# A change to a kernel

A Trainium2 kernel in Tile. Each change is traced through the code before it is run; then its result is given, and at the end why.

## The inputs

The reference program's inputs, by name, type and shape:

~~~text
x: float32 [32, 128, 128]
ctx_1024: float32 [32, 128, 128]
L0_attn_ddlerp_w: float32 [128, 128]
L0_attn_mix_r: float32 [128]
L0_attn_mix_k: float32 [128]
L0_attn_mix_v: float32 [128]
L0_attn_mix_g: float32 [128]
L0_attn_mix_w: float32 [128]
L0_attn_r_w: float32 [128, 128]
L0_attn_k_w: float32 [128, 128]
L0_attn_v_w: float32 [128, 128]
L0_attn_g_w: float32 [128, 128]
L0_attn_w_w: float32 [128, 128]
L0_attn_out_w: float32 [128, 128]
L0_attn_gn_weight: float32 [128]
L0_attn_gn_bias: float32 [128]
L0_xattn_wq_w: float32 [128, 1024]
L0_xattn_wq_b: float32 [1024]
L0_xattn_wk_w: float32 [128, 1024]
L0_xattn_wk_b: float32 [1024]
L0_xattn_wv_w: float32 [128, 1024]
L0_xattn_wv_b: float32 [1024]
L0_xattn_mk: float32 [1, 128, 1024]
L0_xattn_mv: float32 [1, 128, 1024]
L0_xattn_wo_w: float32 [1024, 128]
L0_xattn_wo_b: float32 [128]
L0_ffn_router_w: float32 [8, 128]
L0_ffn_w1: float32 [8, 512, 128]
L0_ffn_b1: float32 [8, 512]
L0_ffn_w2: float32 [8, 128, 512]
L0_ffn_b2: float32 [8, 128]
L1_attn_mask: int32 [2, 256]
L1_attn_Wq: float32 [128, 128]
L1_attn_Wk: float32 [128, 128]
L1_attn_Wv: float32 [128, 128]
L1_attn_gq: float32 [8]
L1_attn_bq: float32 [8]
L1_attn_gk: float32 [8]
L1_attn_bk: float32 [8]
L1_attn_Wo: float32 [128, 128]
L1_attn_bo: float32 [128]
L1_xattn_W_proj: float32 [128, 128]
L1_xattn_b_proj: float32 [128]
L1_ffn_weight: float32 [128, 128]
L1_ffn_bias: float32 [128]
L1_ffn_delta_w: float32 [128, 4]
L1_ffn_delta_act: float32 [1]
~~~

## The kernel

This version passes the check below.

~~~python
import math
from contextlib import ExitStack
import numpy as np
import concourse.bass as bass
import concourse.tile as tile
from concourse import mybir
from concourse._compat import with_exitstack
from concourse.masks import make_identity
F32 = mybir.dt.float32
BF16 = mybir.dt.bfloat16
I32 = mybir.dt.int32
AF = mybir.ActivationFunctionType
ALU = mybir.AluOpType
AX = mybir.AxisListType
PSUM = bass.MemoryType.PSUM
P = 128
NB, T, D = 32, 128, 128
GB = 4
NG = NB // GB
GT = GB * T
H, DH = 16, 8
XH, XD = 16, 64
E, FF = 8, 512
NF = FF // P
NEG = -1e30
LN_EPS = 1e-5
GN_EPS = 0.00064
WINDOW = 64
COLS = {}
for _name, _n in (("mix_r", 1), ("mix_k", 1), ("mix_v", 1), ("mix_g", 1), ("mix_w", 1),
                  ("gn_w", 1), ("gn_b", 1), ("bq", 8), ("bk", 8), ("b1", E * NF),
                  ("gq", 1), ("lbq", 1), ("gk", 1), ("lbk", 1)):
    _at = sum(n for _, n in COLS.values())
    COLS[_name] = (_at, _n)
NCOL = sum(n for _, n in COLS.values())
ROWS = {}
for _name, _n in (("bv", XH * XD), ("wo_b", D), ("bo", D), ("b_proj", D), ("f_b", D), ("d_act", 1)):
    _at = sum(n for _, n in ROWS.values())
    ROWS[_name] = (_at, _n)
NROW = sum(n for _, n in ROWS.values())
RW_DD, RW_K, RW_G, RW_W, RW_OUT, RW_R, RW_V = 0, 1, 2, 3, 4, 5, 5 + DH
NRW = 5 + 2 * DH
@with_exitstack
def decoder_kernel(ctx: ExitStack, tc: tile.TileContext, a: dict, out: bass.AP):
    nc = tc.nc
    vec, act, pool, pe, sync = nc.vector, nc.scalar, nc.gpsimd, nc.tensor, nc.sync
    const = ctx.enter_context(tc.tile_pool(name="const", bufs=1))
    small = ctx.enter_context(tc.tile_pool(name="small", bufs=3))
    work = ctx.enter_context(tc.tile_pool(name="work", bufs=2))
    ps_big = ctx.enter_context(tc.tile_pool(name="ps_big", bufs=2, space=PSUM))
    ps_sm = ctx.enter_context(tc.tile_pool(name="ps_sm", bufs=4, space=PSUM))
    def big(name):
        return ps_big.tile([P, 2, 512], F32, tag="big", name=name)
    def bank(shape, name):
        return ps_sm.tile(shape, F32, tag="sm", name=name)
    def load(name, shape, src):
        t = const.tile(shape, F32, tag=name, name=name)
        sync.dma_start(out=t, in_=src)
        return t
    x = []
    xv = a["x"].rearrange("b t d -> t b d")
    ov = out.rearrange("b t d -> t b d")
    for g in range(NG):
        xg = const.tile([P, GB, D], F32, tag=f"x{g}", name=f"x{g}")
        x.append(xg)
    def load_x(g):
        sync.dma_start(out=x[g], in_=xv[:, g * GB : (g + 1) * GB, :])
    load_x(0)
    layer0 = ExitStack()
    rw_pool = layer0.enter_context(tc.tile_pool(name="rw", bufs=2))
    rw = rw_pool.tile([P, NRW, D], F32, tag="rw", bufs=1, name="rw")
    sync.dma_start(out=rw, in_=a["rw"])
    cols = load("cols", [P, NCOL], a["cols"])
    for g in range(1, NG):
        load_x(g)
    rows = load("rows", [P, NROW], a["rows"].partition_broadcast(P))
    wq = load("wq", [P, XH * XD], a["wq"])
    wk = load("wk", [P, XH * XD], a["wk"])
    wv = load("wv", [P, XH * XD], a["wv"])
    mkT = load("mkT", [P, 8, T], a["mkT"].rearrange("(c p) m -> p c m", p=P))
    mvx = const.tile([P, XH, XD + 1], F32, tag="mvx", name="mvx")
    sync.dma_start(out=mvx[:, :, 0:XD], in_=a["mv"].rearrange("p (h d) -> p h d", d=XD))
    pool.memset(mvx[:, :, XD : XD + 1], 1.0)
    wo = load("wo", [P, 8, D], a["wo"].rearrange("(c p) n -> p c n", p=P))
    rwt = load("rwt", [P, E], a["routerT"])
    b2 = load("b2", [E, D], a["b2"])
    w1 = load("w1", [P, E * FF], a["w1T"])
    w2 = load("w2", [P, NF, E * D], a["w2T"].rearrange("(f p) n -> p f n", p=P))
    wqkv = load("wqkv", [P, 3 * D], a["wqkvT"])
    wproj = load("wproj", [P, 2, D], a["woT"].rearrange("(c p) n -> p c n", p=P))
    fw = load("fw", [P, D], a["fw"])
    fdw = load("fdw", [P, 4], a["fdw"])
    def col(name, i=0):
        at, n = COLS[name]
        assert i < n
        return cols[:, at + i : at + i + 1]
    def row(name):
        at, n = ROWS[name]
        return rows[:, at : at + n]
    ident = const.tile([P, P], F32, tag="ident", name="ident")
    make_identity(nc, ident)
    ident16 = const.tile([P, P], BF16, tag="ident16", name="ident16")
    vec.tensor_copy(ident16, ident)
    hm = const.tile([P, H], F32, tag="hm", name="hm")
    pool.memset(hm, 1.0)
    pool.affine_select(out=hm, in_=hm, pattern=[[-DH, H]], compare_op=ALU.is_ge, fill=0.0,
                       base=0, channel_multiplier=1)
    pool.affine_select(out=hm, in_=hm, pattern=[[DH, H]], compare_op=ALU.is_ge, fill=0.0,
                       base=DH - 1, channel_multiplier=-1)
    gmean = const.tile([P, H], F32, tag="gmean", name="gmean")
    vec.tensor_scalar_mul(gmean, hm, 1.0 / DH)
    hms = const.tile([P, H], F32, tag="hms", name="hms")
    vec.tensor_scalar_mul(hms, hm, 1.0 / math.sqrt(DH))
    center = const.tile([P, H, DH], F32, tag="center", name="center")
    vec.scalar_tensor_tensor(out=center, in0=hm.unsqueeze(2).to_broadcast([P, H, DH]),
                             scalar=-1.0 / DH, in1=ident.rearrange("p (h d) -> p h d", d=DH),
                             op0=ALU.mult, op1=ALU.add)
    causal = const.tile([P, T], BF16, tag="causal", name="causal")
    pool.memset(causal, 0.0)
    pool.affine_select(out=causal, in_=causal, pattern=[[-1, T]], compare_op=ALU.is_ge, fill=NEG,
                       base=0, channel_multiplier=1)
    band = const.tile([P, T], BF16, tag="band", name="band")
    pool.memset(band, 0.0)
    pool.affine_select(out=band, in_=band, pattern=[[-1, T]], compare_op=ALU.is_ge, fill=NEG,
                       base=WINDOW, channel_multiplier=1)
    pool.affine_select(out=band, in_=band, pattern=[[1, T]], compare_op=ALU.is_ge, fill=NEG,
                       base=WINDOW, channel_multiplier=-1)
    mhalf = const.tile([P, P], F32, tag="mhalf", name="mhalf")
    pool.memset(mhalf, -0.5)
    rank = const.tile([P, 1, E], F32, tag="rank", name="rank")
    pool.iota(rank, pattern=[[-1, E]], base=E, channel_multiplier=0,
              allow_small_or_imprecise_dtypes=True)
    def bc(ap, n):
        return ap.unsqueeze(len(ap.shape)).to_broadcast([*ap.shape, n])
    def layernorm(g, tag):
        st = small.tile([P, GB, 6], F32, tag="ln_st", name=f"{tag}_st{g}")
        mvar = small.tile([P, GB, 2], F32, tag="ln_mv", name=f"{tag}_mv{g}")
        for i in range(GB):
            vec.bn_stats(st[:, i], x[g][:, i])
            vec.bn_aggr(mvar[:, i], st[:, i])
        ve = small.tile([P, GB], F32, tag="ln_ve", name=f"{tag}_ve{g}")
        vec.tensor_scalar_add(ve, mvar[:, :, 1], LN_EPS)
        rstd = small.tile([P, GB], F32, tag="ln_rstd", name=f"{tag}_rstd{g}")
        pool.tensor_tensor(rstd, ve, mhalf[:, 0:GB], ALU.pow)
        xn = work.tile([P, GB, D], F32, tag="xn", name=f"{tag}_xn{g}")
        for i in range(GB):
            vec.tensor_scalar(xn[:, i], x[g][:, i], mvar[:, i, 0:1], rstd[:, i : i + 1],
                              ALU.subtract, ALU.mult)
        return xn
    def transposed(src, name):
        ps = bank([P, GB, T], name)
        for i in range(GB):
            pe.transpose(ps[:, i], src[:, i], ident)
        return ps
    def layernorm_T(g, tag):
        ps = transposed(layernorm(g, tag), f"{tag}_xnp{g}")
        xnT = work.tile([P, GB, T], F32, tag="xnT", name=f"{tag}_xnT{g}")
        act.copy(xnT, ps)
        return xnT
    def residual(g, y_ps):
        vec.tensor_add(x[g], x[g], y_ps)
    def add_bias(g, name):
        pool.tensor_add(x[g], x[g], row(name).unsqueeze(1).to_broadcast([P, GB, D]))
    def rwkv(g, wp):
        xp = wp.tile([P, GB, T + 1], F32, tag="xp", name=f"xp{g}")
        pool.memset(xp[:, :, 0:1], 0.0)
        ps = transposed(layernorm(g, "rw"), f"rw_xnp{g}")
        act.copy(xp[:, :, 1 : T + 1], ps)
        xc, xs = xp[:, :, 1 : T + 1], xp[:, :, 0:T]
        def w(i):
            return rw[:, i, :]
        def flat(t):
            return t.rearrange("p b t -> p (b t)")
        dd_ps = bank([P, GB, T], f"dd_ps{g}")
        pe.matmul(dd_ps, w(RW_DD), xs, start=True, stop=True)
        dd = wp.tile([P, GB, T], F32, tag="dd", name=f"dd{g}")
        act.activation(dd, dd_ps, AF.Tanh)
        act.activation(dd, dd, AF.Sigmoid)
        dx = wp.tile([P, GB, T], F32, tag="dx", name=f"dx{g}")
        pool.tensor_sub(dx, xc, xs)
        la = wp.tile([P, GB, T], F32, tag="la", name=f"la{g}")
        lb = wp.tile([P, GB, T], F32, tag="lb", name=f"lb{g}")
        vec.tensor_mul(dd, dd, dx)
        pool.tensor_add(la, xs, dd)
        pool.tensor_sub(lb, dx, dd)
        def lerp(mix):
            t = wp.tile([P, GB, T], F32, tag="lerp", bufs=6, name=f"l_{mix}{g}")
            vec.scalar_tensor_tensor(out=t, in0=lb, scalar=col(mix), in1=la,
                                     op0=ALU.mult, op1=ALU.add)
            return t
        lk, lw = lerp("mix_k"), lerp("mix_w")
        k_ps = bank([P, GB, T], f"k_ps{g}")
        pe.matmul(k_ps, w(RW_K), lk, start=True, stop=True)
        k_sb = wp.tile([P, GB, T], F32, tag="k_sb", name=f"k_sb{g}")
        act.copy(k_sb, k_ps)
        w_ps = bank([P, GB, T], f"w_ps{g}")
        pe.matmul(w_ps, w(RW_W), lw, start=True, stop=True)
        dec = wp.tile([P, GB, T], F32, tag="dec", name=f"dec{g}")
        act.activation(dec, w_ps, AF.Sigmoid)
        pool.tensor_scalar(dec, dec, math.exp(-0.5), 1.0, ALU.mult, ALU.mult)
        pool.memset(dec[:, :, 0:1], 0.0)
        lr, lv, lg = lerp("mix_r"), lerp("mix_v"), lerp("mix_g")
        g_ps = bank([P, GB, T], f"g_ps{g}")
        pe.matmul(g_ps, w(RW_G), lg, start=True, stop=True)
        gate = wp.tile([P, GB, T], F32, tag="gate", name=f"gate{g}")
        act.activation(gate, g_ps, AF.Sigmoid)
        vec.tensor_mul(gate, gate, g_ps)
        cen_ps = bank([P, GB, T], f"cen_ps{g}")
        for j in range(DH):
            vr = big(f"vr{g}_{j}")
            pe.matmul(vr[:, 0], w(RW_V + j), lv, start=True, stop=True)
            pe.matmul(vr[:, 1], w(RW_R + j), lr, start=True, stop=True)
            u = wp.tile([P, GT], F32, tag="u", name=f"u{g}_{j}")
            vec.tensor_mul(u, flat(k_sb), vr[:, 0])
            s = wp.tile([P, GT], F32, tag="s", name=f"s{g}_{j}")
            vec.tensor_tensor_scan(s, flat(dec), u, 0.0, ALU.mult, ALU.add)
            o = wp.tile([P, GT], F32, tag="o", name=f"o{g}_{j}")
            vec.tensor_mul(o, s, vr[:, 1])
            pe.matmul(flat(cen_ps), center.rearrange("p h d -> p (h d)"), o,
                      start=(j == 0), stop=(j == DH - 1))
        cen = wp.tile([P, GB, T], F32, tag="cen", name=f"cen{g}")
        act.copy(cen, cen_ps)
        sq = wp.tile([P, GB, T], F32, tag="sq", name=f"sq{g}")
        act.activation(sq, cen_ps, AF.Square)
        var_ps = bank([P, GB, H], f"var_ps{g}")
        for b in range(GB):
            pe.matmul(var_ps[:, b], sq[:, b], gmean, start=True, stop=True)
        ve = small.tile([P, GB, H], F32, tag="gn_ve", name=f"gn_ve{g}")
        vec.tensor_scalar_add(ve, var_ps, GN_EPS)
        rstd = small.tile([P, GB, H], F32, tag="gn_rstd", name=f"gn_rstd{g}")
        pool.tensor_tensor(rstd, ve, mhalf[:, 0 : GB * H].rearrange("p (b h) -> p b h", b=GB), ALU.pow)
        rexp = wp.tile([P, GB, H, DH], F32, tag="rexp", name=f"rexp{g}")
        pool.tensor_copy(rexp, bc(rstd, DH))
        rs_ps = bank([P, GB, T], f"rs_ps{g}")
        for b in range(GB):
            pe.transpose(rs_ps[:, b], rexp[:, b].rearrange("p h d -> p (h d)"), ident)
        vec.tensor_mul(cen, cen, rs_ps)
        pool.tensor_scalar(cen, cen, col("gn_w"), col("gn_b"), ALU.mult, ALU.add)
        pool.tensor_mul(cen, cen, gate)
        y_ps = bank([P, GB, D], f"rw_y{g}")
        for b in range(GB):
            pe.matmul(y_ps[:, b], cen[:, b], w(RW_OUT), start=True, stop=True)
        residual(g, y_ps)
    def load_ctxT(g):
        t = work.tile([P, GB, T], F32, tag="ctxT", name=f"ctxT{g}")
        sync.dma_start(out=t, in_=a["ctxT"][:, g * GT : (g + 1) * GT].rearrange("p (b t) -> p b t", t=T))
        return t
    def xattn0(g, wp):
        cT = load_ctxT(g)
        xnT = layernorm_T(g, "xa")
        add_bias(g, "wo_b")
        qT, kT = [], []
        for c in range(8):
            q_ps = bank([P, GB, T], f"xq_ps{g}_{c}")
            pe.matmul(q_ps, wq[:, c * P : (c + 1) * P], xnT, start=True, stop=True)
            t = wp.tile([P, GB, T], F32, tag="xqT", bufs=12, name=f"xqT{g}_{c}")
            vec.tensor_scalar(t, q_ps, col("bq", c), 1.0 / math.sqrt(XD), ALU.add, ALU.mult)
            qT.append(t)
            k_ps = bank([P, GB, T], f"xk_ps{g}_{c}")
            pe.matmul(k_ps, wk[:, c * P : (c + 1) * P], cT, start=True, stop=True)
            t = wp.tile([P, GB, T], F32, tag="xkT", bufs=12, name=f"xkT{g}_{c}")
            act.activation(t, k_ps, AF.Identity, bias=col("bk", c))
            kT.append(t)
        y_ps = None
        for b in range(GB):
            n = f"{g}_{b}"
            vx = wp.tile([P, XH, XD + 1], F32, tag="vx", name=f"vx{n}")
            pool.memset(vx[:, :, XD : XD + 1], 1.0)
            v_ps = big(f"v_ps{n}")
            for j in range(2):
                pe.matmul(v_ps[:, j], cT[:, b], wv[:, j * 512 : (j + 1) * 512], start=True, stop=True)
            vec.tensor_add(vx[:, :, 0:XD], v_ps.rearrange("p j (h d) -> p (j h) d", d=XD),
                           row("bv").rearrange("p (h d) -> p h d", d=XD))
            o_sb = wp.tile([P, XH, XD], F32, tag="o_sb", name=f"xo{n}")
            for q4 in range(4):
                m = f"{n}_{q4}"
                sc = big(f"sc{m}")
                for pp in range(2):
                    for par in range(2):
                        r = slice(par * XD, (par + 1) * XD)
                        c = 2 * q4 + pp
                        at = pp * 2 * T
                        pe.matmul(sc[:, par, at : at + T], qT[c][r, b], kT[c][r, b],
                                  start=True, stop=True)
                        pe.matmul(sc[:, par, at + T : at + 2 * T], qT[c][r, b], mkT[r, c],
                                  start=True, stop=True)
                nm = small.tile([P, 2, 2], F32, tag="nm", name=f"nm{m}")
                vec.tensor_reduce(nm, sc.rearrange("p j (c k) -> p j c k", k=2 * T), AX.X, ALU.max,
                                  negate=True)
                e = wp.tile([P, 2, 2, 2, T], F32, tag="e", name=f"e{m}")
                for par in range(2):
                    for pp in range(2):
                        act.activation(e[:, pp, par], sc[:, par, pp * 2 * T : (pp + 1) * 2 * T]
                                       .rearrange("p (c k) -> p c k", k=T),
                                       AF.Exp, bias=nm[:, par, pp : pp + 1])
                eT = wp.tile([P, 4, 2, T], F32, tag="eT", name=f"eT{m}")
                for pp in range(2):
                    tr = bank([P, 2, 2, T], f"tr{m}_{pp}")
                    for par in range(2):
                        for c in range(2):
                            pe.transpose(tr[:, par, c], e[:, pp, par, c], ident)
                    (act.copy if pp else vec.tensor_copy)(eT[:, 2 * pp : 2 * pp + 2], tr)
                av = bank([P, 4, XD + 1], f"av{m}")
                for i in range(4):
                    pe.matmul(av[:, i], eT[:, i, 0], vx[:, 4 * q4 + i], start=True, stop=False)
                    pe.matmul(av[:, i], eT[:, i, 1], mvx[:, 4 * q4 + i], start=False, stop=True)
                rs = small.tile([P, 4], F32, tag="xrs", name=f"xrs{m}")
                vec.reciprocal(rs, av[:, :, XD])
                vec.tensor_mul(o_sb[:, 4 * q4 : 4 * q4 + 4], av[:, :, 0:XD], bc(rs, XD))
            oT = wp.tile([P, 8, T], F32, tag="oT", name=f"xoT{n}")
            of = o_sb.rearrange("p h d -> p (h d)")
            for half in range(2):
                tr = bank([P, 4, T], f"otr{n}_{half}")
                for i in range(4):
                    c = half * 4 + i
                    pe.transpose(tr[:, i], of[:, c * P : (c + 1) * P], ident)
                (act.copy if half else vec.tensor_copy)(oT[:, half * 4 : half * 4 + 4], tr)
            y_ps = bank([P, D], f"xy{n}")
            for c in range(8):
                pe.matmul(y_ps, oT[:, c], wo[:, c], start=(c == 0), stop=(c == 7))
            vec.tensor_add(x[g][:, b], x[g][:, b], y_ps)
    def moe(g, wp):
        xnT = layernorm_T(g, "moe")
        lg_ps = bank([P, GB, E], f"lg_ps{g}")
        for b in range(GB):
            pe.matmul(lg_ps[:, b], xnT[:, b], rwt, start=True, stop=True)
        def st(shape, tag):
            return small.tile(shape, F32, tag=tag, name=f"{tag}{g}")
        lg = st([P, GB, E], "lg")
        vec.tensor_copy(lg, lg_ps)
        def first_max(src, i):
            m = st([P, GB], f"m{i}")
            vec.tensor_reduce(m, src, AX.X, ALU.max)
            hot = st([P, GB, E], f"hot{i}")
            vec.tensor_tensor(hot, src, bc(m, E), ALU.is_equal)
            vec.tensor_mul(hot, hot, rank.to_broadcast([P, GB, E]))
            km = st([P, GB], f"km{i}")
            vec.tensor_reduce(km, hot, AX.X, ALU.max)
            vec.tensor_tensor(hot, hot, bc(km, E), ALU.is_equal)
            return m, hot
        m1, hot1 = first_max(lg, 1)
        rest = st([P, GB, E], "rest")
        vec.scalar_tensor_tensor(out=rest, in0=hot1, scalar=-3e38, in1=lg, op0=ALU.mult, op1=ALU.add)
        m2, hot2 = first_max(rest, 2)
        th = st([P, GB], "th")
        vec.tensor_sub(th, m1, m2)
        act.activation(th, th, AF.Tanh, scale=0.5)
        wa, wb = st([P, GB], "wa"), st([P, GB], "wb")
        vec.tensor_scalar(wa, th, 0.5, 0.5, ALU.mult, ALU.add)
        vec.tensor_scalar(wb, th, -0.5, 0.5, ALU.mult, ALU.add)
        wg = st([P, GB, E], "wg")
        vec.tensor_mul(hot1, hot1, bc(wa, E))
        vec.tensor_mul(hot2, hot2, bc(wb, E))
        vec.tensor_add(wg, hot1, hot2)
        wgT_ps = bank([E, GB, T], f"wgT_ps{g}")
        for b in range(GB):
            pe.transpose(wgT_ps[:, b], wg[:, b], ident)
        wgT = small.tile([E, GB, T], F32, tag="wgT", name=f"wgT{g}")
        act.copy(wgT, wgT_ps)
        b_ps = bank([P, GB, D], f"b2_ps{g}")
        for b in range(GB):
            pe.matmul(b_ps[:, b], wgT[:, b], b2, start=True, stop=True)
        residual(g, b_ps)
        for e in range(E):
            hT = wp.tile([P, NF, GB, T], F32, tag="hT", name=f"hT{g}_{e}")
            for f2 in range(NF // 2):
                h_ps = big(f"h_ps{g}_{e}_{f2}")
                for i in range(2):
                    f = 2 * f2 + i
                    pe.matmul(h_ps[:, i], w1[:, e * FF + f * P : e * FF + (f + 1) * P], xnT,
                              start=True, stop=True)
                    act.activation(hT[:, f].rearrange("p b t -> p (b t)"), h_ps[:, i], AF.Gelu,
                                   bias=col("b1", e * NF + f))
            y_ps = bank([P, GB, D], f"moe_y{g}_{e}")
            for b in range(GB):
                for f in range(NF):
                    pe.matmul(y_ps[:, b], hT[:, f, b], w2[:, f, e * D : (e + 1) * D],
                              start=(f == 0), stop=(f == NF - 1))
            for b in range(GB):
                vec.scalar_tensor_tensor(out=x[g][:, b], in0=y_ps[:, b], scalar=wg[:, b, e : e + 1],
                                         in1=x[g][:, b], op0=ALU.mult, op1=ALU.add)
    def attn16(g, tag, wp, qT, kT, headmask, vx, mask, w_out):
        o_sb = wp.tile([P, GB, H, DH], F32, tag="o16", name=f"{tag}_o{g}")
        for b in range(GB):
            n = f"{tag}{g}_{b}"
            km = wp.tile([P, H, T], F32, tag="km", name=f"km{n}")
            pool.tensor_mul(km, kT[:, b].unsqueeze(1).to_broadcast([P, H, T]), bc(headmask, T))
            eT = wp.tile([P, H, T], F32, tag="eT16", name=f"eT{n}")
            for half in range(2):
                m = f"{n}_{half}"
                sc = big(f"sc{m}")
                for j in range(2):
                    h0 = half * 8 + j * 4
                    scj = sc[:, j].rearrange("p (h k) -> p h k", k=T)
                    pe.matmul(scj, ident16, mask.unsqueeze(1).to_broadcast([P, 4, T]),
                              start=True, stop=False)
                    pe.matmul(scj, qT[:, b], km[:, h0 : h0 + 4], start=False, stop=True)
                scv = sc.rearrange("p j (h k) -> p (j h) k", k=T)
                nm = small.tile([P, 8], F32, tag="nm16", name=f"nm{m}")
                vec.tensor_reduce(nm, scv, AX.X, ALU.max, negate=True)
                e = wp.tile([P, 8, T], F32, tag="e16", name=f"e{m}")
                vec.tensor_add(e, scv, bc(nm, T))
                act.activation(e, e, AF.Exp)
                for j in range(2):
                    tr = bank([P, 4, T], f"tr{m}_{j}")
                    for i in range(4):
                        pe.transpose(tr[:, i], e[:, 4 * j + i], ident)
                    h0 = half * 8 + j * 4
                    act.copy(eT[:, h0 : h0 + 4], tr)
            av = bank([P, H, DH + 1], f"av{n}")
            for h in range(H):
                pe.matmul(av[:, h], eT[:, h], vx[:, b, h], start=True, stop=True)
            rs = small.tile([P, H], F32, tag="rs16", name=f"rs{n}")
            vec.reciprocal(rs, av[:, :, DH])
            vec.tensor_mul(o_sb[:, b], av[:, :, 0:DH], bc(rs, DH))
        ps = transposed(o_sb.rearrange("p b h d -> p b (h d)"), f"{tag}_otr{g}")
        oT = wp.tile([P, GB, T], F32, tag="oT16", name=f"{tag}_oT{g}")
        act.copy(oT, ps)
        y_ps = bank([P, GB, D], f"{tag}_y{g}")
        for b in range(GB):
            pe.matmul(y_ps[:, b], oT[:, b], w_out, start=True, stop=True)
        residual(g, y_ps)
    def attn1(g, wp):
        xnT = layernorm_T(g, "sa")
        add_bias(g, "bo")
        qk = wp.tile([P, GB, 2 * H, DH], F32, tag="qk", name=f"qk{g}")
        vx = wp.tile([P, GB, H, DH + 1], F32, tag="vx16", name=f"sa_vx{g}")
        pool.memset(vx[:, :, :, DH : DH + 1], 1.0)
        for b in range(GB):
            ps = bank([P, 3 * H, DH], f"qkv_ps{g}_{b}")
            pe.matmul(ps.rearrange("p h d -> p (h d)"), xnT[:, b], wqkv, start=True, stop=True)
            act.copy(qk[:, b], ps[:, 0 : 2 * H])
            vec.tensor_copy(vx[:, b, :, 0:DH], ps[:, 2 * H : 3 * H])
        ng = GB * 2 * H
        qkv = qk.rearrange("p b h d -> p (b h) d")
        mean = small.tile([P, ng], F32, tag="qk_mean", name=f"qk_mean{g}")
        vec.tensor_reduce(mean, qkv, AX.X, ALU.add)
        vec.tensor_scalar_mul(mean, mean, 1.0 / DH)
        vec.tensor_sub(qkv, qkv, bc(mean, DH))
        sq = wp.tile([P, ng, DH], F32, tag="qk_sq", name=f"qk_sq{g}")
        act.activation(sq, qkv, AF.Square)
        var = small.tile([P, ng], F32, tag="qk_var", name=f"qk_var{g}")
        vec.tensor_reduce(var, sq, AX.X, ALU.add)
        vec.tensor_scalar(var, var, 1.0 / DH, LN_EPS, ALU.mult, ALU.add)
        rstd = small.tile([P, ng], F32, tag="qk_rstd", name=f"qk_rstd{g}")
        pool.tensor_tensor(rstd, var, mhalf[:, 0:ng], ALU.pow)
        vec.tensor_mul(qkv, qkv, bc(rstd, DH))
        res = []
        for i, (gg, bb) in enumerate((("gq", "lbq"), ("gk", "lbk"))):
            ps = transposed(qk[:, :, i * H : (i + 1) * H].rearrange("p b h d -> p b (h d)"), f"qkT{i}_ps{g}")
            t = wp.tile([P, GB, T], F32, tag=f"qkT{i}", name=f"qkT{i}_{g}")
            vec.tensor_scalar(t, ps, col(gg), col(bb), ALU.mult, ALU.add)
            res.append(t)
        return lambda: attn16(g, "sa", wp, res[0], res[1], hm, vx, causal, wproj[:, 0])
    def xattn1(g, wp):
        cT = load_ctxT(g)
        cx = wp.tile([P, GB, D], F32, tag="cx", name=f"cx{g}")
        sync.dma_start(out=cx, in_=a["ctx"].rearrange("b t d -> t b d")[:, g * GB : (g + 1) * GB])
        vx = wp.tile([P, GB, H, DH + 1], F32, tag="vx16", name=f"wa_vx{g}")
        pool.memset(vx[:, :, :, DH : DH + 1], 1.0)
        for b in range(GB):
            pool.tensor_copy(vx[:, b, :, 0:DH], cx[:, b].rearrange("p (h d) -> p h d", d=DH))
        xnT = layernorm_T(g, "wa")
        add_bias(g, "b_proj")
        return lambda: attn16(g, "wa", wp, xnT, cT, hms, vx, band, wproj[:, 1])
    RND = 0.5 * 1.5 * 2.0**23
    def quantise(src, nblk, factor, wp, tag):
        amax = small.tile([P, nblk], F32, tag=f"{tag}_amax", name=f"{tag}_amax")
        vec.tensor_reduce(amax, src, AX.X, ALU.max, apply_absolute_value=True)
        vec.tensor_scalar_max(amax, amax, 1e-30)
        vec.tensor_single_scalar(amax.bitcast(I32), amax.bitcast(I32), 0x7F800000, ALU.bitwise_and)
        scale = small.tile([P, nblk], F32, tag=f"{tag}_scale", name=f"{tag}_scale")
        factor(scale, amax)
        inv = small.tile([P, nblk], F32, tag=f"{tag}_inv", name=f"{tag}_inv")
        vec.reciprocal(inv, scale)
        shape = [P, nblk, 32]
        t = wp.tile(shape, F32, tag=f"{tag}_t", name=f"{tag}_t")
        vec.tensor_mul(t, src, bc(inv, 32))
        vec.tensor_scalar(t, t, 6.0, -6.0, ALU.min, ALU.max)
        c = wp.tile(shape, F32, tag=f"{tag}_c", name=f"{tag}_c")
        vec.tensor_single_scalar(c.bitcast(I32), t.bitcast(I32), 0x7F800000, ALU.bitwise_and)
        vec.tensor_scalar(c, c, 1.0, 4.0, ALU.max, ALU.min)
        vec.scalar_tensor_tensor(out=t, in0=c, scalar=RND, in1=t, op0=ALU.mult, op1=ALU.add)
        vec.scalar_tensor_tensor(out=t, in0=c, scalar=-RND, in1=t, op0=ALU.mult, op1=ALU.add)
        vec.tensor_mul(t, t, bc(scale, 32))
        return t
    def delta_factor(src, n, tag):
        f = const.tile([P, n], F32, tag=tag, name=tag)
        act.activation(f, src, AF.Tanh, scale=4.0)
        act.activation(f, f, AF.Exp, scale=0.5 * math.log(2.0))
        vec.tensor_scalar_mul(f, f, 0.25)
        return f
    def ffn_weights(wp):
        wf = delta_factor(fdw, 4, "fw_f")
        af = delta_factor(row("d_act"), 1, "fa_f")
        w_q = quantise(fw.rearrange("p (n k) -> p n k", k=32), 4,
                       lambda o, i: vec.tensor_mul(o, i, wf), wp, "fwq")
        ps = bank([P, P], "fwq_ps")
        pe.transpose(ps, w_q.rearrange("p n k -> p (n k)"), ident)
        wqT = const.tile([P, P], F32, tag="fwqT", name="fwqT")
        vec.tensor_copy(wqT, ps)
        return wqT, af
    def ffn(g, wp, wqT, af):
        xn = layernorm(g, "ff")
        add_bias(g, "f_b")
        y = quantise(xn.rearrange("p b (n k) -> p (b n) k", k=32), GB * 4,
                     lambda o, i: vec.tensor_scalar_mul(o, i, af), wp, "fx")
        ps = transposed(y.rearrange("p (b n) k -> p b (n k)", b=GB), f"fyT_ps{g}")
        yT = wp.tile([P, GB, T], F32, tag="fyT", name=f"fyT{g}")
        act.copy(yT, ps)
        y_ps = bank([P, GB, D], f"fy_ps{g}")
        for b in range(GB):
            pe.matmul(y_ps[:, b], yT[:, b], wqT, start=True, stop=True)
        residual(g, y_ps)
    with layer0:
        for g in range(NG):
            rwkv(g, rw_pool)
    for name, layer in (("xattn0", xattn0), ("moe", moe)):
        with tc.tile_pool(name=name, bufs=2) as wp:
            for g in range(NG):
                layer(g, wp)
    for name, layer in (("attn1", attn1), ("xattn1", xattn1)):
        with tc.tile_pool(name=name, bufs=2) as wp:
            attend = layer(0, wp)
            for g in range(NG):
                following = layer(g + 1, wp) if g + 1 < NG else None
                attend()
                attend = following
    with tc.tile_pool(name="ffn", bufs=2) as wp:
        wqT, af = ffn_weights(wp)
        for g in range(NG):
            ffn(g, wp, wqT, af)
            sync.dma_start(out=ov[:, g * GB : (g + 1) * GB, :], in_=x[g])
def _layout(i):
    f = {k: np.asarray(v) for k, v in i.items()}
    def per_head(w, j):
        return np.repeat(w.reshape(H, DH, D)[:, j], DH, axis=0).T
    r_w, v_w = f["L0_attn_r_w"], f["L0_attn_v_w"]
    rw = [f[f"L0_attn_{n}"].T for n in ("ddlerp_w", "k_w", "g_w", "w_w", "out_w")]
    rw += [per_head(r_w, j) for j in range(DH)] + [per_head(v_w, j) for j in range(DH)]
    c = {f"mix_{m}": f[f"L0_attn_mix_{m}"] for m in "rkvgw"}
    c |= {"gn_w": f["L0_attn_gn_weight"], "gn_b": f["L0_attn_gn_bias"],
          "bq": f["L0_xattn_wq_b"], "bk": f["L0_xattn_wk_b"], "b1": f["L0_ffn_b1"],
          "gq": np.tile(f["L1_attn_gq"], H), "lbq": np.tile(f["L1_attn_bq"], H),
          "gk": np.tile(f["L1_attn_gk"], H), "lbk": np.tile(f["L1_attn_bk"], H)}
    r = {"bv": f["L0_xattn_wv_b"], "wo_b": f["L0_xattn_wo_b"], "bo": f["L1_attn_bo"],
         "b_proj": f["L1_xattn_b_proj"], "f_b": f["L1_ffn_bias"], "d_act": f["L1_ffn_delta_act"]}
    got = {
        "x": f["x"],
        "ctx": f["ctx_1024"],
        "ctxT": f["ctx_1024"].reshape(NB * T, D).T,
        "rw": np.stack(rw, axis=1),
        "cols": np.concatenate([c[n].reshape(-1, P).T for n in COLS], axis=1),
        "rows": np.concatenate([r[n].reshape(-1) for n in ROWS]),
        "wq": f["L0_xattn_wq_w"],
        "wk": f["L0_xattn_wk_w"],
        "wv": f["L0_xattn_wv_w"],
        "mkT": f["L0_xattn_mk"][0].T,
        "mv": f["L0_xattn_mv"][0],
        "wo": f["L0_xattn_wo_w"],
        "routerT": f["L0_ffn_router_w"].T,
        "b2": f["L0_ffn_b2"],
        "w1T": f["L0_ffn_w1"].reshape(E * FF, D).T,
        "w2T": f["L0_ffn_w2"].transpose(2, 0, 1).reshape(FF, E * D),
        "wqkvT": np.concatenate([f[f"L1_attn_W{n}"].T for n in "qkv"], axis=1),
        "woT": np.concatenate([f["L1_attn_Wo"].T, f["L1_xattn_W_proj"].T], axis=0),
        "fw": f["L1_ffn_weight"],
        "fdw": f["L1_ffn_delta_w"],
    }
    return {n: np.ascontiguousarray(v) for n, v in got.items()}
def kernel(**inputs):
    import concourse.bacc as bacc
    from concourse.bass_utils import run_bass_kernel_spmd as run
    nc = bacc.Bacc("TRN2", target_bir_lowering=False, num_devices=1)
    arrays, aps = {}, {}
    for name, v in _layout(inputs).items():
        arrays[f"in_{name}"] = v
        aps[name] = nc.dram_tensor(f"in_{name}", v.shape, mybir.dt.from_np(v.dtype), kind="ExternalInput").ap()
    out = nc.dram_tensor("out_0", (NB, T, D), F32, kind="ExternalOutput").ap()
    with tile.TileContext(nc) as tc:
        decoder_kernel(tc, aps, out)
    r = run(nc, [arrays], core_ids=[0])
    return r.results[0]["out_0"]
~~~

## The check

Each version is built for the chip and then run in the instruction-level simulator with its race detector on. The run must end, and the outputs must be finite and agree with the reference within bounds. A version can fail by a data race, a semaphore race, a deadlock, NaN or inf, wrong values, a read of memory that it has not written, or a refusal by the build. The simulator fills memory that was never written with NaN and refuses most reads of bytes that still belong to an earlier tile. Tile gives a tile its slot at its first write; tiles of one tag take their slots in the order in which the code first writes them, while other ready work may be reordered; a deadlock over slots is found when the kernel is built.

## Change 1, to the kernel above

~~~diff
--- before.py
+++ after.py
@@ -28,7 +28,7 @@
 WINDOW = 64
 COLS = {}
 for _name, _n in (("mix_r", 1), ("mix_k", 1), ("mix_v", 1), ("mix_g", 1), ("mix_w", 1),
-                  ("gn_w", 1), ("gn_b", 1), ("bq", 8), ("bk", 8), ("b1", E * NF),
+                  ("gn_w", 1), ("gn_b", 1), ("bq", 8), ("bk", 8),
                   ("gq", 1), ("lbq", 1), ("gk", 1), ("lbk", 1)):
     _at = sum(n for _, n in COLS.values())
     COLS[_name] = (_at, _n)
@@ -38,6 +38,9 @@
     _at = sum(n for _, n in ROWS.values())
     ROWS[_name] = (_at, _n)
 NROW = sum(n for _, n in ROWS.values())
+CAP = NB * T
+BLK = 2 * P
+NBLK = (2 * CAP + E * (BLK - 1)) // BLK
 RW_DD, RW_K, RW_G, RW_W, RW_OUT, RW_R, RW_V = 0, 1, 2, 3, 4, 5, 5 + DH
 NRW = 5 + 2 * DH
 @with_exitstack
@@ -84,8 +87,6 @@
     wo = load("wo", [P, 8, D], a["wo"].rearrange("(c p) n -> p c n", p=P))
     rwt = load("rwt", [P, E], a["routerT"])
     b2 = load("b2", [E, D], a["b2"])
-    w1 = load("w1", [P, E * FF], a["w1T"])
-    w2 = load("w2", [P, NF, E * D], a["w2T"].rearrange("(f p) n -> p f n", p=P))
     wqkv = load("wqkv", [P, 3 * D], a["wqkvT"])
     wproj = load("wproj", [P, 2, D], a["woT"].rearrange("(c p) n -> p c n", p=P))
     fw = load("fw", [P, D], a["fw"])
@@ -130,6 +131,21 @@
     rank = const.tile([P, 1, E], F32, tag="rank", name="rank")
     pool.iota(rank, pattern=[[-1, E]], base=E, channel_multiplier=0,
               allow_small_or_imprecise_dtypes=True)
+    ut = const.tile([P, P], BF16, tag="ut", name="ut")
+    pool.memset(ut, 1.0)
+    pool.affine_select(out=ut, in_=ut, pattern=[[1, P]], compare_op=ALU.is_ge, fill=0.0,
+                       base=-1, channel_multiplier=-1)
+    ones16 = const.tile([P, P], BF16, tag="ones16", name="ones16")
+    pool.memset(ones16, 1.0)
+    region = const.tile([P, 1, E], F32, tag="region", name="region")
+    pool.iota(region, pattern=[[CAP, E]], base=0, channel_multiplier=0,
+              allow_small_or_imprecise_dtypes=True)
+    blkno = const.tile([1, NBLK, 1], F32, tag="blkno", name="blkno")
+    pool.iota(blkno, pattern=[[1, NBLK]], base=0, channel_multiplier=0,
+              allow_small_or_imprecise_dtypes=True)
+    dram = ctx.enter_context(tc.tile_pool(name="dram", bufs=1, space=bass.MemoryType.DRAM))
+    xreg = dram.tile([E * CAP, D], F32, tag="xreg", name="xreg")
+    yreg = dram.tile([E * CAP, D], F32, tag="yreg", name="yreg")
     def bc(ap, n):
         return ap.unsqueeze(len(ap.shape)).to_broadcast([*ap.shape, n])
     def layernorm(g, tag):
@@ -319,13 +335,20 @@
             for c in range(8):
                 pe.matmul(y_ps, oT[:, c], wo[:, c], start=(c == 0), stop=(c == 7))
             vec.tensor_add(x[g][:, b], x[g][:, b], y_ps)
-    def moe(g, wp):
-        xnT = layernorm_T(g, "moe")
+    wgt = const.tile([P, NB, 2], F32, tag="wgt", name="wgt")
+    slot = const.tile([P, 2, NB], I32, tag="slot", name="slot")
+    taken = const.tile([P, NB + 1, E], BF16, tag="taken", name="taken")
+    pool.memset(taken[:, 0], 0.0)
+    def route(g):
+        xn = layernorm(g, "moe")
+        ps = transposed(xn, f"moe_xnp{g}")
+        xnT = work.tile([P, GB, T], F32, tag="xnT", name=f"moe_xnT{g}")
+        act.copy(xnT, ps)
         lg_ps = bank([P, GB, E], f"lg_ps{g}")
         for b in range(GB):
             pe.matmul(lg_ps[:, b], xnT[:, b], rwt, start=True, stop=True)
-        def st(shape, tag):
-            return small.tile(shape, F32, tag=tag, name=f"{tag}{g}")
+        def st(shape, tag, dt=F32):
+            return small.tile(shape, dt, tag=tag, name=f"{tag}{g}")
         lg = st([P, GB, E], "lg")
         vec.tensor_copy(lg, lg_ps)
         def first_max(src, i):
@@ -345,13 +368,33 @@
         th = st([P, GB], "th")
         vec.tensor_sub(th, m1, m2)
         act.activation(th, th, AF.Tanh, scale=0.5)
-        wa, wb = st([P, GB], "wa"), st([P, GB], "wb")
+        b0 = g * GB
+        wa, wb = wgt[:, b0 : b0 + GB, 0], wgt[:, b0 : b0 + GB, 1]
         vec.tensor_scalar(wa, th, 0.5, 0.5, ALU.mult, ALU.add)
         vec.tensor_scalar(wb, th, -0.5, 0.5, ALU.mult, ALU.add)
-        wg = st([P, GB, E], "wg")
-        vec.tensor_mul(hot1, hot1, bc(wa, E))
-        vec.tensor_mul(hot2, hot2, bc(wb, E))
-        vec.tensor_add(wg, hot1, hot2)
+        wg, w2nd = st([P, GB, E], "wg"), st([P, GB, E], "w2nd")
+        vec.tensor_mul(wg, hot1, bc(wa, E))
+        vec.tensor_mul(w2nd, hot2, bc(wb, E))
+        vec.tensor_add(wg, wg, w2nd)
+        both = st([P, GB, E], "both", BF16)
+        vec.tensor_add(both, hot1, hot2)
+        for b in range(GB):
+            vec.tensor_add(taken[:, b0 + b + 1], taken[:, b0 + b], both[:, b])
+        pl_ps = bank([P, GB, E], f"pl_ps{g}")
+        pe.matmul(pl_ps, ut, both, start=True, stop=False)
+        pe.matmul(pl_ps, ones16, taken[:, b0 : b0 + GB], start=False, stop=True)
+        pl = st([P, GB, E], "pl")
+        vec.tensor_add(pl, pl_ps, region.to_broadcast([P, GB, E]))
+        for i, hot in enumerate((hot1, hot2)):
+            vec.tensor_mul(hot, hot, pl)
+            at = st([P, GB], f"at{i}")
+            vec.tensor_reduce(at, hot, AX.X, ALU.add)
+            vec.tensor_copy(slot[:, i, b0 : b0 + GB], at)
+        for b in range(GB):
+            for i in range(2):
+                pool.indirect_dma_start(
+                    out=xreg, out_offset=bass.IndirectOffsetOnAxis(ap=slot[:, i, b0 + b : b0 + b + 1], axis=0),
+                    in_=xn[:, b], in_offset=None)
         wgT_ps = bank([E, GB, T], f"wgT_ps{g}")
         for b in range(GB):
             pe.transpose(wgT_ps[:, b], wg[:, b], ident)
@@ -361,23 +404,72 @@
         for b in range(GB):
             pe.matmul(b_ps[:, b], wgT[:, b], b2, start=True, stop=True)
         residual(g, b_ps)
-        for e in range(E):
-            hT = wp.tile([P, NF, GB, T], F32, tag="hT", name=f"hT{g}_{e}")
-            for f2 in range(NF // 2):
-                h_ps = big(f"h_ps{g}_{e}_{f2}")
-                for i in range(2):
-                    f = 2 * f2 + i
-                    pe.matmul(h_ps[:, i], w1[:, e * FF + f * P : e * FF + (f + 1) * P], xnT,
-                              start=True, stop=True)
-                    act.activation(hT[:, f].rearrange("p b t -> p (b t)"), h_ps[:, i], AF.Gelu,
-                                   bias=col("b1", e * NF + f))
-            y_ps = bank([P, GB, D], f"moe_y{g}_{e}")
-            for b in range(GB):
-                for f in range(NF):
-                    pe.matmul(y_ps[:, b], hT[:, f, b], w2[:, f, e * D : (e + 1) * D],
-                              start=(f == 0), stop=(f == NF - 1))
-            for b in range(GB):
-                vec.scalar_tensor_tensor(out=x[g][:, b], in0=y_ps[:, b], scalar=wg[:, b, e : e + 1],
+    def block_table():
+        n_ps = bank([1, E], "n_ps")
+        pe.matmul(n_ps, ones16[:, 0:1], taken[:, NB], start=True, stop=True)
+        def st(shape, tag, dt=F32):
+            return const.tile(shape, dt, tag=tag, name=tag)
+        nb_i = st([1, E], "nb_i", I32)
+        vec.tensor_scalar_add(nb_i, n_ps, BLK - 1.0)
+        vec.tensor_single_scalar(nb_i, nb_i, BLK.bit_length() - 1, ALU.arith_shift_right)
+        end = st([1, 1, E], "end")
+        vec.tensor_copy(end[:, 0], nb_i)
+        for e in range(1, E):
+            vec.tensor_add(end[:, :, e : e + 1], end[:, :, e : e + 1], end[:, :, e - 1 : e])
+        past = st([1, NBLK, E], "past")
+        vec.tensor_tensor(past, blkno.to_broadcast([1, NBLK, E]), end.to_broadcast([1, NBLK, E]), ALU.is_ge)
+        ex = st([1, NBLK], "ex")
+        vec.tensor_reduce(ex, past, AX.X, ALU.add)
+        vec.tensor_scalar_min(ex, ex, E - 1.0)
+        vec.tensor_mul(past, past, end.to_broadcast([1, NBLK, E]))
+        first = st([1, NBLK], "first")
+        vec.tensor_reduce(first, past, AX.X, ALU.max)
+        vec.tensor_sub(first, blkno[:, :, 0], first)
+        vec.tensor_scalar_mul(first, first, float(BLK))
+        vec.scalar_tensor_tensor(out=first, in0=ex, scalar=float(CAP), in1=first, op0=ALU.mult, op1=ALU.add)
+        vec.tensor_scalar_mul(ex, ex, float(P))
+        tab = st([1, 2, NBLK], "tab", I32)
+        vec.tensor_copy(tab[:, 0], first)
+        vec.tensor_copy(tab[:, 1], ex)
+        return tab
+    stored = []
+    def expert_block(j, tab, wp):
+        with tc.issue_after(stored[-4].ins) if j >= 4 else ExitStack():
+            row0 = sync.value_load(tab[0:1, 0, j : j + 1], min_val=0, max_val=E * CAP - BLK)
+            wrow = sync.value_load(tab[0:1, 1, j : j + 1], min_val=0, max_val=(E - 1) * P)
+        wt = wp.tile([P, 2 * FF + NF], F32, tag="wt", bufs=3, name=f"wt{j}")
+        sync.dma_start(out=wt, in_=a["wexp"][bass.ds(wrow, P), :])
+        xr = wp.tile([P, 2, D], F32, tag="xr", bufs=3, name=f"xr{j}")
+        sync.dma_start(out=xr, in_=xreg[bass.ds(row0, BLK), :].rearrange("(c p) d -> p c d", p=P))
+        tr = bank([P, 2, P], f"xr_ps{j}")
+        for c in range(2):
+            pe.transpose(tr[:, c], xr[:, c], ident)
+        xT = wp.tile([P, 2, P], F32, tag="xT", name=f"xT{j}")
+        vec.tensor_copy(xT, tr)
+        hT = wp.tile([P, NF, BLK], F32, tag="hT", name=f"hT{j}")
+        h_ps = big(f"h_ps{j}").rearrange("p a (c t) -> p (a c) t", t=BLK)
+        for f in range(NF):
+            pe.matmul(h_ps[:, f], wt[:, f * P : (f + 1) * P], xT.rearrange("p c t -> p (c t)"),
+                      start=True, stop=True)
+            act.activation(hT[:, f], h_ps[:, f], AF.Gelu, bias=wt[:, 2 * FF + f : 2 * FF + f + 1])
+        y_ps = bank([P, 2, D], f"moe_y{j}")
+        for c in range(2):
+            for f in range(NF):
+                pe.matmul(y_ps[:, c], hT[:, f, c * P : (c + 1) * P], wt[:, FF + f * P : FF + (f + 1) * P],
+                          start=(f == 0), stop=(f == NF - 1))
+        yr = wp.tile([P, 2, D], F32, tag="yr", name=f"yr{j}")
+        vec.tensor_copy(yr, y_ps)
+        stored.append(sync.dma_start(out=yreg[bass.ds(row0, BLK), :].rearrange("(c p) d -> p c d", p=P),
+                                     in_=yr))
+    def combine(g, wp):
+        for b in range(GB):
+            for i in range(2):
+                at = g * GB + b
+                yg = wp.tile([P, D], F32, tag="yg", bufs=8, name=f"yg{at}_{i}")
+                pool.indirect_dma_start(
+                    out=yg, out_offset=None, in_=yreg,
+                    in_offset=bass.IndirectOffsetOnAxis(ap=slot[:, i, at : at + 1], axis=0))
+                vec.scalar_tensor_tensor(out=x[g][:, b], in0=yg, scalar=wgt[:, at, i : i + 1],
                                          in1=x[g][:, b], op0=ALU.mult, op1=ALU.add)
     def attn16(g, tag, wp, qT, kT, headmask, vx, mask, w_out):
         o_sb = wp.tile([P, GB, H, DH], F32, tag="o16", name=f"{tag}_o{g}")
@@ -515,10 +607,16 @@
     with layer0:
         for g in range(NG):
             rwkv(g, rw_pool)
-    for name, layer in (("xattn0", xattn0), ("moe", moe)):
-        with tc.tile_pool(name=name, bufs=2) as wp:
-            for g in range(NG):
-                layer(g, wp)
+    with tc.tile_pool(name="xattn0", bufs=2) as wp:
+        for g in range(NG):
+            xattn0(g, wp)
+            route(g)
+    with tc.tile_pool(name="moe", bufs=2) as wp:
+        tab = block_table()
+        for j in range(NBLK):
+            expert_block(j, tab, wp)
+        for g in range(NG):
+            combine(g, wp)
     for name, layer in (("attn1", attn1), ("xattn1", xattn1)):
         with tc.tile_pool(name=name, bufs=2) as wp:
             attend = layer(0, wp)
@@ -540,7 +638,7 @@
     rw += [per_head(r_w, j) for j in range(DH)] + [per_head(v_w, j) for j in range(DH)]
     c = {f"mix_{m}": f[f"L0_attn_mix_{m}"] for m in "rkvgw"}
     c |= {"gn_w": f["L0_attn_gn_weight"], "gn_b": f["L0_attn_gn_bias"],
-          "bq": f["L0_xattn_wq_b"], "bk": f["L0_xattn_wk_b"], "b1": f["L0_ffn_b1"],
+          "bq": f["L0_xattn_wq_b"], "bk": f["L0_xattn_wk_b"],
           "gq": np.tile(f["L1_attn_gq"], H), "lbq": np.tile(f["L1_attn_bq"], H),
           "gk": np.tile(f["L1_attn_gk"], H), "lbk": np.tile(f["L1_attn_bk"], H)}
     r = {"bv": f["L0_xattn_wv_b"], "wo_b": f["L0_xattn_wo_b"], "bo": f["L1_attn_bo"],
@@ -560,8 +658,10 @@
         "wo": f["L0_xattn_wo_w"],
         "routerT": f["L0_ffn_router_w"].T,
         "b2": f["L0_ffn_b2"],
-        "w1T": f["L0_ffn_w1"].reshape(E * FF, D).T,
-        "w2T": f["L0_ffn_w2"].transpose(2, 0, 1).reshape(FF, E * D),
+        "wexp": np.concatenate(
+            [f["L0_ffn_w1"].transpose(0, 2, 1),
+             f["L0_ffn_w2"].transpose(0, 2, 1).reshape(E, NF, P, D).transpose(0, 2, 1, 3).reshape(E, P, FF),
+             f["L0_ffn_b1"].reshape(E, NF, P).transpose(0, 2, 1)], axis=2).reshape(E * P, 2 * FF + NF),
         "wqkvT": np.concatenate([f[f"L1_attn_W{n}"].T for n in "qkv"], axis=1),
         "woT": np.concatenate([f["L1_attn_Wo"].T, f["L1_xattn_W_proj"].T], axis=0),
         "fw": f["L1_ffn_weight"],
~~~

### Trace

1. Hunks in order.
- COLS loses `b1`. `CAP`=4096, `BLK`=256 and `NBLK`=(8192+8*255)//256=10232//256=39 appear.
- The resident `w1` and `w2` loads go (16 KiB per partition each).
- New const tiles: `ut`, `ones16`, `region`, `blkno`. New DRAM tiles: `xreg` and `yreg`, each 32768 rows of 128 fp32.
- `moe` becomes `route`, adding `wgt`, `slot`, `taken`, `both`, `pl`, `at0` and `at1`, and scattering `xn` rows into `xreg`.
- `block_table`, `expert_block` and `combine` are new, with tags wt, xr, xT, hT, yr and yg, and PSUM tags big and sm.
- The driver runs `route(g)` after `xattn0(g)`, then 39 blocks, then the combines.
- The host layout builds `wexp` of 1024 rows by 1028 columns.

2. Host layout. Does `wexp` match its use? w1 gives [E, D, FF] in columns 0..511. The old w2 transpose shows w2 as [E, D, FF]. The new one gives [E, FF, D], then [E, NF, P, D], then [E, P, NF*D], so `wt[:, FF + f * P : ...]` is [hidden row, output column] for chunk f. b1 lands at 1024+f with hidden rows on partitions. The slices agree, and nothing else calls `col("b1", ...)`.

3. Rank within an expert. `ut` keeps 1 where m-1-k >= 0, so k < m. `pe.matmul(pl_ps, ut, both, start=True, stop=False)` counts earlier tokens of the same batch. The second matmul adds column sums of `taken[:, b0+b]`, the earlier batches. At b=0 `taken[:, 0]` is the memset zero; at b=31 each entry is at most 31, exact in bf16. Both matmuls cover the same 32 columns in one bank, the first with start, so accumulation is sound.

4. Slot numbers. `pl` adds e*4096. `hot * pl` summed over E leaves one term, at most 7*4096+4095=32767, exact in fp32 and in the int32 copy. The two experts of a token differ because `rest` pushes the first one to -3e38. Hence each (token, choice) has its own row and one scatter never repeats an index. `hot1` and `hot2` stay 0/1 until `pl` is applied, since `wg` and `w2nd` take the weighted copies.

5. Block table. `n_ps` is [1, 8], from the column sum of `taken[:, 32]`. `nb_i`=(n+255)>>8; `BLK.bit_length() - 1` is 8. `end` is a running sum, with each addition reading the preceding updated entry. With hypothetical counts 1000, 1050, ...: nb=4, 5, ..., end=4, 9, .... At j=0: past all 0, ex=0, first=0, row0=0. At j=6: one past, ex=1, first=(6-4)*256+4096=4608. Both are right.

6. Tail blocks. What happens for j at or above end[7]? ex=8 is clamped to 7, the largest past end is end[7], and row0=7*4096+(j-end[7])*256. That starts over at expert 7's first rows with expert 7's weights, so it recomputes the same values over the same `yreg` rows where those rows are real. The Trainium skill's DMA page says two DMAs are not ordered by their queue, only by a completion semaphore; Tile supplies semaphores from its access history on `yreg`. How it compares two register-held ranges is not printed, so no finding rests there.

7. Which rows of `xreg` are written, and which are read? The only writer is
`pool.indirect_dma_start(out=xreg, out_offset=..., in_=xn[:, b], ...)`, which writes n_e rows from e*4096 for each expert, 8192 rows in total. The reader is
`sync.dma_start(out=xr, in_=xreg[bass.ds(row0, BLK), :]...)`, which always reads 256 rows. For n_0=1000, block 3 reads rows 768..1023 while rows 1000..1023 have no writer. No memset or load fills `xreg`; the diff only creates it with `dram.tile`. The read is fully written only if every expert's count is a multiple of 256. Tail blocks can reach further unwritten rows too. Eight data-dependent counts summing to 8192 will essentially never all be multiples of 256.

8. Does anything mask the padding before use? `xr` is transposed whole, `xT` copied whole, and all 256 columns enter the matmul and Gelu. No predicate follows the count. The padded results would go only to padded `yreg` rows, which `combine` never gathers. That makes the arithmetic harmless if the padding is finite and the transpose only moves values. The simulator, however, fills unwritten bytes with NaN, and the check counts an unwritten read as a failure. Even if the DMA were let through, NaN would reach `xr` and the PE transpose. If the transpose were evaluated as the product with identity, NaN times 0 would also spoil the real tokens of that chunk.

9. Registers and order. `stored[-4]` at j=4 is block 0's store, on the same sync engine as the value loads. Block 0's store waits on block 0's computation, so the edge points backwards in time and closes no cycle. `wt` and `xr` with 3 buffers wait for block j-3, also earlier. Bounds: row0 is at most 32512 for a full region, and wrow is at most 896, within the stated limits.

10. Space and PSUM. 32 KiB leave const. The moe pool needs about 12.3 KiB for wt, 8 KiB for hT, 4 KiB for yg and a few KiB more, so there is room. `h_ps` holds two f chunks per bank; Gelu of f=0 and the matmul of f=1 share it, and Tile serialises two engines within one bank. Each f is a complete start/stop group, so the second start clears only bits, not the first chunk's data.

11. `yg` gathers rows at exactly the slots that were scattered, all covered by some block of their expert, so `combine` reads stored rows. Its `wgt` columns are written in `route`.

12. Weighing. Routing, ranks, table, weights and slots hold up. The unwritten padding rows of `xreg` are read in the first partial block, on every schedule, before any output is stored. The forecast is a failure as a read of never-written memory; the close alternative is that it is first reported as NaN on the way. A pass would require DRAM scratch to start out finite, against the stated fill.

Verdict before the run: it reads memory that it has not written, or goes out of bounds (chance of passing: 10 in 100).

### Result

The version produced NaN or inf.

~~~text
NonfiniteError: xreg_165 has 23296 nan elements, 71.09375%
~~~

## Why change 1 failed

Another version passed the same check. Against the failing version (the hunks that bear on the fault; 6 others are left out):

~~~diff
--- before.py
+++ after.py
@@ -145,7 +145,13 @@
               allow_small_or_imprecise_dtypes=True)
     dram = ctx.enter_context(tc.tile_pool(name="dram", bufs=1, space=bass.MemoryType.DRAM))
     xreg = dram.tile([E * CAP, D], F32, tag="xreg", name="xreg")
-    yreg = dram.tile([E * CAP, D], F32, tag="yreg", name="yreg")
+    yblk = dram.tile([NBLK * BLK, D], F32, tag="yblk", name="yblk")
+    zero = const.tile([P, 2048], F32, tag="zero", name="zero")
+    pool.memset(zero, 0.0)
+    for e in range(E):
+        act.dma_start(out=xreg[e * CAP : (e + 1) * CAP, :].rearrange("(p r) d -> p (r d)", p=P)
+                      .rearrange("p (a n) -> p a n", n=2048),
+                      in_=zero.unsqueeze(1).to_broadcast([P, CAP * D // P // 2048, 2048]))
     def bc(ap, n):
         return ap.unsqueeze(len(ap.shape)).to_broadcast([*ap.shape, n])
     def layernorm(g, tag):
~~~

`NonfiniteError: xreg_165 has 23296 nan elements, 71.09375%` gives 23296/0.7109375 = 32768 elements. That is 256 × 128, one whole `xreg[bass.ds(row0, BLK), :]` read. 23296/128 = 182 rows are NaN, so 74 of the 256 rows had been written.

The only writer of `xreg` is the indirect scatter, `out=xreg` from `in_=xn[:, b]`. It fills only as many rows of each expert's region as that expert has tokens. Each block nevertheless loads all 256 rows, and no line fills the padding. Likely this was an expert's last partial block, with a count leaving remainder 74; the message does not name the block.

The rule comes from the check's text: memory never written holds NaN.

The repair's `pool.memset(zero, 0.0)` and the eight `act.dma_start(out=xreg[...])` fills write every row of `xreg`, so the padding is finite. That cures the read. In the failing version the padded results go to rows that `combine` never gathers; the repair's hunks that use `yblk` are not printed.

On a chip, stale DRAM bytes would be read. If they are finite, the padding is discarded. If some are NaN, harm depends on whether the transpose multiplies by the identity or only moves data. The Trainium skill gives `out = in.T @ identity` but does not settle the NaN case. Not run.

The trace in hindsight. The forecast was right: the unwritten padding was found, and the message reports it as NaN in the `xreg` read itself. Step 7 decided it, naming the only writer and the fixed 256-row read; step 8 added that NaN would show up. One false number: step 10 says "about 12.3 KiB for wt", but 3 × 1028 × 4 = 12336 bytes, or 12.05 KiB; nothing depends on it. The other counts hold: 39 blocks, 4608, 32512, 896.

The result settles step 12's alternative, since the report came as NaN. It does not settle how Tile orders register-held ranges of `yreg` (step 6), nor whether a transpose spreads NaN to real tokens (step 8).

To carry over. When dense work is replaced by data-dependent row scatters read back in fixed-size blocks, list which rows the scatter writes and which the block read covers, and find the line that fills the difference.
